# A change to a kernel

A Trainium2 kernel in raw Bass. Each change is traced through the code before it is run; then its result is given, and at the end why.

## The inputs

From the reference program:

~~~python
kernel_name = 'mk_gps_d1_gnn_r8_54e721'
~~~

The reference program's inputs, by name, type and shape:

~~~text
x: float32 [6250, 256]
src: int32 [100000]
dst: int32 [100000]
L0_gnn_Wq: float32 [256, 256]
L0_gnn_bq: float32 [256]
L0_gnn_Wk: float32 [256, 256]
L0_gnn_bk: float32 [256]
L0_gnn_Wv: float32 [256, 256]
L0_gnn_bv: float32 [256]
L0_gnn_Wskip: float32 [256, 256]
L0_gnn_bskip: float32 [256]
L0_gnn_ln1_g: float32 [256]
L0_gnn_ln1_b: float32 [256]
L0_gnn_W1: float32 [256, 1024]
L0_gnn_b1: float32 [1024]
L0_gnn_W2: float32 [1024, 256]
L0_gnn_b2: float32 [256]
L0_gnn_ln2_g: float32 [256]
L0_gnn_ln2_b: float32 [256]
L0_mix_Wqkv: float32 [256, 768]
L0_mix_Wout: float32 [256, 256]
L0_mix_gamma: float32 [256]
L0_ffn_router_w: float32 [8, 256]
L0_ffn_w1: float32 [8, 256, 256]
L0_ffn_b1: float32 [8, 256]
L0_ffn_w2: float32 [8, 256, 256]
L0_ffn_b2: float32 [8, 256]
~~~

## The kernel

This version passes the check below. Parts that the changes do not touch are left out, as marked.

~~~python
import concourse.bass as bass
from concourse import mybir
from contextlib import ExitStack
F32 = mybir.dt.float32
BF16 = mybir.dt.bfloat16
I32 = mybir.dt.int32
U32 = mybir.dt.uint32
ALU = mybir.AluOpType
ACT = mybir.ActivationFunctionType
AX = mybir.AxisListType.X
N, D = 6250, 256
E = 100000
P = 125
NT = N // P
EG = 2 * P
NG = E // EG
H, HD = 4, D // 4
# ... lines 18 to 22 left out
NGR = NT // 2
# ... lines 24 to 29 left out
SPC = 8
NCH = 57
NSTEP = NCH * SPC
T = 2 * SPC
R = H * T
VH = HD + 1
SLOT = H * VH
RING = 3
# ... lines 38 to 40 left out
def ds(start, size):
    return bass.ds(start, size)
def wait(eng, sem, value):
    if isinstance(value, int) and value <= 0:
        return
    eng.wait_ge(sem, value)
# ... lines 47 to 58 left out
def rsqrt_newton(dve, cnt, var, half, y, t):
    yi, ti = y.bitcast(I32), t.bitcast(I32)
    cnt.chain(dve.tensor_scalar(t, var, EPS, None, ALU.add))
    cnt.mark(dve.tensor_scalar(half, t, -0.5, None, ALU.mult))
    cnt.chain(dve.tensor_scalar(yi, ti, 1, None, ALU.arith_shift_right))
    cnt.chain(dve.tensor_scalar(yi, yi, -1, MAGIC, ALU.mult, ALU.add))
    for _ in range(3):
        cnt.chain(dve.tensor_tensor(t, y, y, ALU.mult))
        cnt.chain(dve.tensor_tensor(t, t, half, ALU.mult))
        cnt.chain(dve.scalar_tensor_tensor(y, t, 1.5, y, ALU.add, ALU.mult))
# ... lines 69 to 91 left out
class Consts:
    def __init__(self, ctx, nc):
# ... lines 94 to 99 left out
        self.slots = sb("slots", [P, NT + 1, SLOT])
        self.mixmat = sb("mixmat", [128, KC, D])
def node_phase(nc, c, x, w, kv_d, s1_d, qm_d):
    with ExitStack() as ctx:
# ... lines 104 to 113 left out
        kmix = sb("kmix", [P, NT, D])
        vmix = sb("vmix", [P, NT, KC, 129])
# ... lines 116 to 123 left out
        st = sb("st", [P, 6])
# ... lines 125 to 168 left out
        last_k = NT // 2 - 1
# ... lines 170 to 178 left out
        def _(sp):
# ... lines 180 to 184 left out
            def load(k, b):
                wait(sp, s_xn, 2 * k + b - 1 if not isinstance(k, int) or k else 0)
                sp.dma_start(xt[:, b, :], x[ds((2 * k + b) * P, P), :]).then_inc(s_x[b], 16)
            def store(k, b):
# ... lines 189 to 191 left out
                sp.dma_start(kv_d[ds(n * P, P), :], kv[:, b, :]).then_inc(s_kvo[b], 16)
                sp.dma_start(s1_d[ds(n * P, P), :], s1[:, b, :]).then_inc(s_s1o[b], 16)
                sp.wait_ge(s_qm, n + 1)
                sp.dma_start(qm_d[ds(n * P, P), :], qm[:, b, :]).then_inc(s_qmo[b], 16)
# ... lines 196 to 208 left out
            for s in (s_kvo, s_s1o, s_qmo):
                for b in range(2):
                    sp.wait_ge(s[b], 16 * (NT // 2))
        @block.vector
        def _(dve):
            def norm(k, b):
# ... lines 215 to 217 left out
                cnt.chain(dve.bn_stats(st[:, :], xt[:, b, :]))
                hold(dve, cell[:, :])
                cnt.chain(dve.bn_aggr(mv[:, :], st[:, :]))
# ... lines 221 to 228 left out
            def tile(k, b):
# ... lines 230 to 233 left out
                dve.tensor_tensor(c.slots[:, ds(n + 1, 1), 0:D].rearrange("p a d -> p (a d)"),
                                  pqk[0:P, 0:D], bias[:, 0, :], ALU.add)
                if again:
                    dve.wait_ge(s_kvo[b], 16 * k)
                dve.tensor_tensor(kv[:, b, 0:D], pqk[0:P, D:2 * D], bias[:, 1, :], ALU.add).then_inc(s_qk, 1)
                dve.wait_ge(s_g[1], n + 1)
                dve.tensor_tensor(kv[:, b, D:2 * D], pvs[0:P, 0:D], bias[:, 2, :], ALU.add)
# ... lines 241 to 243 left out
                dve.tensor_tensor(s1[:, b, :], pvs[0:P, D:2 * D], xnb[:, b, :], ALU.add).then_inc(s_vs, 1)
                if not (isinstance(k, int) and n == NT - 1):
# ... lines 246 to 260 left out
                cnt.chain(dve.tensor_reduce(hm[:, 1, :], e3, AX, ALU.add))
# ... lines 262 to 275 left out
            def shift(k, b):
                n = 2 * k + b
                wait(dve, s_cx, n - 1 if not isinstance(k, int) or k else 0)
                dve.tensor_tensor(ek[:, b, :], kmix[:, ds(n, 1), :].rearrange("p a d -> p (a d)"), mb[:, :],
                                  ALU.subtract).then_inc(s_ks, 1)
            tiles(dve, shift)
            dve.wait_ge(s_cx, NT)
# ... lines 283 to 292 left out
        def _(pool):
            pool.memset(vmix[:, :, :, 128:129], 1.0).then_inc(s_one, 1)
            pool.wait_ge(s_b, 64)
            def tile(k, b):
# ... lines 297 to 301 left out
                pool.tensor_tensor(xnb[:, b, :], xn[:, b, :], bias[:, 3, :], ALU.add).then_inc(s_xnb, 1)
# ... lines 303 to 310 left out
        def _(act):
            def tile(k, b):
# ... lines 313 to 316 left out
                act.activation(xnT[:, b, :, :], pT[:, 0:2 * P].rearrange("p (c n) -> p c n", c=KC),
                               ACT.Copy).then_inc(s_Tc, 1)
                act.wait_ge(s_eqr, n + 1)
                act.activation(eq[:, b, :], eq[:, b, :], ACT.Exp).then_inc(s_eq, 1)
                act.wait_ge(s_g[2], n + 1)
                act.activation(kmix[:, ds(n, 1), :].rearrange("p a d -> p (a d)"), pmqk[0:P, D:2 * D],
                               ACT.Copy).then_inc(s_km, 1)
                act.wait_ge(s_g[3], n + 1)
                act.activation(vmix[:, ds(n, 1), :, 0:128].rearrange("p a c d -> p (a c) d"),
                               pmv[0:P, 0:D].rearrange("p (c d) -> p c d", c=KC), ACT.Copy).then_inc(s_vm, 1)
            tiles(act, tile)
            def keyexp(k, b):
                act.wait_ge(s_ks, 2 * k + b + 1)
                act.activation(ek[:, b, :], ek[:, b, :], ACT.Exp).then_inc(s_ek, 1)
            tiles(act, keyexp)
        @block.tensor
        def _(pe):
            def turn(n, b):
                pe.wait_ge(s_xn, n + 1)
                wait(pe, s_Tc, n)
# ... lines 337 to 340 left out
            def project(n, b, g, out, weights, freed):
                for s in freed:
                    wait(pe, s, n)
# ... lines 344 to 346 left out
            def tile(k, b, turns=True):
# ... lines 348 to 350 left out
                project(n, b, 1, pvs[0:P, :], lambda cc: wg[:, cc, 2 * D:4 * D], [s_vs])
                if not (isinstance(k, int) and n == NT - 1):
                    turn(n + 1, 1 - b)
                project(n, b, 2, pmqk[0:P, :], lambda cc: wm[:, cc, 0:2 * D], [s_eqr, s_km])
                project(n, b, 3, pmv[0:P, 0:D], lambda cc: wm[:, cc, 2 * D:3 * D], [s_vm])
            pe.wait_ge(s_w, 16 * 6)
            turn(0, 0)
            tiles(pe, tile)
            pe.wait_ge(s_rm, NT)
            pe.wait_ge(s_Tc, NT)
            for cc in range(KC):
                t = pe.transpose(pT[:, cc * P:(cc + 1) * P], rmax[:, cc * 128:(cc + 1) * 128], c.ident[0:P, 0:P])
            t.then_inc(s_rT, 1)
            pe.wait_ge(s_mc, 1)
            pe.wait_ge(s_vm, NT)
            for cc in range(KC):
                t = pe.transpose(pmv[0:1, cc * 128:(cc + 1) * 128], mcol[:, cc:cc + 1], c.ident[:, :])
            t.then_inc(s_mrT, 1)
            pe.wait_ge(s_mr, 1)
            pe.wait_ge(s_vs, NT)
            pe.matmul(pvs[0:P, 0:D], c.ones[0:1, 0:P], mrow[:, :], start=True, stop=True).then_inc(s_mbT, 1)
            pe.wait_ge(s_one, 1)
            def context(k, b):
                n = 2 * k + b
                pe.wait_ge(s_ek, n + 1)
                for cc in range(KC):
                    m = pe.matmul(pcx[cc][:, 0:129], ek[:, b, cc * 128:(cc + 1) * 128],
                                  vmix[:, ds(n, 1), cc, :].rearrange("p a d -> p (a d)"),
                                  start=isinstance(k, int) and n == 0, stop=isinstance(k, int) and n == NT - 1)
                m.then_inc(s_cx, 1)
            tiles(pe, context)
            pe.wait_ge(s_cn, KC)
            for cc in range(KC):
                t = pe.transpose(pT[:, cc * 128:(cc + 1) * 128], cxn[:, cc, :], c.ident[:, :])
            t.then_inc(s_cT, 1)
            pe.wait_ge(s_cTc, 1)
            for cc in range(KC):
                m = pe.matmul(pqk[:, cc * D:(cc + 1) * D], cxT[:, cc, :], wo[:, cc, :], start=True, stop=True)
            m.then_inc(s_mm, 1)
class Chunk:
    def __init__(self, i, off):
        self.i, self.off = i, off
        self.c, self.ring, self.turn = RING * i + off, off % RING, i + off // RING
    def plus(self, k):
# ... lines 395 to 407 stand in the diff
        def sb(name, shape, dt=F32):
            return ctx.enter_context(nc.sbuf_tensor("e_" + name, shape, dt))
        self.src = sb("src", [P, 2 * NSTEP], I32)
        self.row = sb("row", [P, 2 * NSTEP])
        self.breaks = sb("breaks", [P, 2, 2 * NSTEP], BF16)
        self.mask = sb("mask", [P, 2 * NSTEP], BF16)
        self.keep = sb("keep", [P, NSTEP])
        self.tile = sb("tile", [1, NSTEP], I32)
def step_tables(nc, c, st, src, dst):
    with ExitStack() as ctx:
        def sb(name, shape, dt=F32):
            return ctx.enter_context(nc.sbuf_tensor("t_" + name, shape, dt))
        def sem(name):
            return ctx.enter_context(nc.semaphore("t_" + name))
        raw = sb("raw", [GP, 4, GC, EG], I32)
        val = sb("val", [GP, 4, GC, EG])
        thr = sb("thr", [GP, NT - 1])
        steps = sb("steps", [128, NSTEP])
        le = sb("le", [GP, GC, NT - 1])
        gid = sb("gid", [GP, GC])
        last = sb("last", [GP, GC])
        past = sb("past", [GP, GC, NSTEP])
        gq = sb("gq", [128, NSTEP])
        nq = sb("nq", [128, NSTEP])
        pick = sb("pick", [GP, GC, NSTEP])
        m2 = sb("m2", [P, 2, 2 * NSTEP])
        ps = [ctx.enter_context(nc.psum_tensor(f"t_ps{k}", [128, 512], F32)) for k in range(8)]
        s_set, s_in, s_io = sem("set"), sem("in"), sem("iota")
        s_v, s_past, s_cnt, s_pick, s_got = sem("link"), sem("past"), sem("cnt"), sem("pick"), sem("got")
        block = ctx.enter_context(nc.Block())
        @block.gpsimd
        def _(pool):
            pool.iota(gid[:, :], pattern=[[GP, GC]], base=0, channel_multiplier=1,
                      allow_small_or_imprecise_dtypes=True).then_inc(s_io, 1)
            pool.iota(steps[:, :], pattern=[[1, NSTEP]], base=0, channel_multiplier=0,
                      allow_small_or_imprecise_dtypes=True).then_inc(s_io, 1)
            pool.iota(thr[:, :], pattern=[[P, NT - 1]], base=P, channel_multiplier=0,
                      allow_small_or_imprecise_dtypes=True).then_inc(s_io, 1)
        @block.sync
        def _(sp):
            groups = dst.rearrange("(c g e) -> g c e", g=GP, e=EG)
            rows = dst.rearrange("(g e) -> g e", e=EG)
            sp.dma_start(raw[:, 0, :, :], groups).then_inc(s_in, 16)
# ... lines 451 to 461 left out
        def _(dve):
# ... lines 463 to 474 left out
            cnt.chain(dve.tensor_reduce(last[:, :], le[:, :, :], AX, ALU.add))
            cnt.chain(dve.tensor_tensor(last[:, :], last[:, :], gid[:, :], ALU.add))
# ... lines 477 to 488 left out
            for j in range(2):
                dve.tensor_copy(pair(st.src[:, :])[:, :, j], ps[2 + j][0:P, 0:NSTEP])
                cnt.mark(dve.scalar_tensor_tensor(pair(st.row[:, :])[:, :, j], nq[0:P, :], -float(P),
                                                  ps[j][0:P, 0:NSTEP], ALU.mult, ALU.add))
                for f in range(2):
                    dve.tensor_scalar(pair(st.breaks[:, f, :])[:, :, j], ps[4 + 2 * f + j][0:P, 0:NSTEP],
                                      NEG, None, ALU.mult)
            dve.wait_ge(s_v, cnt.at)
            cnt.mark(dve.tensor_scalar(m2[:, 0, :], st.row[:, :], 0.0, NEG, ALU.is_lt, ALU.mult))
            cnt.chain(dve.tensor_scalar(m2[:, 1, :], st.row[:, :], float(P - 1), NEG, ALU.is_gt, ALU.mult))
            dve.tensor_tensor(st.mask[:, :], m2[:, 0, :], m2[:, 1, :], ALU.add)
            cnt.chain(dve.tensor_scalar(nq[:, :], nq[:, :], float(NT - 1), None, ALU.min))
            dve.tensor_copy(st.tile[:, :], nq[0:1, :])
            dve.memset(st.keep[:, 0:1], 0.0)
            dve.tensor_tensor(st.keep[:, 1:NSTEP], nq[0:P, 1:NSTEP], nq[0:P, 0:NSTEP - 1], ALU.is_equal)
# ... lines 504 to 516 left out
def edge_phase(nc, c, st, kv_d):
    with ExitStack() as ctx:
# ... lines 519 to 524 left out
        kv = sb("kv", [P, RING, SPC, 2, 2 * D])
        idx = sb("idx", [P, RING, T], I32)
        oh = sb("oh", [P, RING, SPC, 2, P])
        ohT = sb("ohT", [P, 2, 2, P])
        prod = sb("prod", [P, 2, D])
        score = sb("score", [P, RING, H, T])
# ... lines 531 to 537 left out
        seg = sb("seg", [R, P])
        ex = sb("ex", [P, RING, H, T])
        row = sb("rows", [1, 6, H, T + 1])
        before = sb("before", [1, 2, H, T])
        fix = sb("fix", [1, 3, H])
        scale = sb("scale", [P, H])
# ... lines 544 to 555 left out
        exT = pX[0:P, 0:R]
        cinT = [pS[0:R, 500 + k:501 + k] for k in range(2)]
        growT = pX[0:P, 136:136 + H]
        RF0, RF1, RFO, RB0, RB1, RBO = range(6)
        s_gath = [[sem(f"rows_in{r}_{s}") for s in range(SPC)] for r in range(RING)]
        names = ("idx_staged", "gather_go", "onehot", "onehotT_psum", "onehotT", "query_rows", "prod", "scored",
                 "masked", "marks", "scoreT", "marksT", "fwd_own", "ends", "fwd_rows", "fwd_carry", "bwd_own",
                 "starts", "bwd_rows", "bwd_carry", "segmax", "shifted", "exped", "maxrow", "exT", "ex",
                 "fixarg", "fixexp", "fixrow", "fixcol", "scale", "rescaled", "weighted", "summed", "added", "link", "turn_go")
        S = {n: sem(n) for n in names}
        block = ctx.enter_context(nc.Block())
        @block.gpsimd
        def _(pool):
            def gather(k):
                for s in range(SPC):
                    free = (k.c - RING) * SPC + s + 1
                    if s == 0:
                        wait(pool, S["weighted"], free)
                        pool.tensor_copy(idx[:, k.ring, :], st.src[:, ds(k.c * T, T)]).then_inc(S["idx_staged"], 1)
                        pool.wait_ge(S["idx_staged"], k.c + 1)
                    else:
                        wait(pool, S["weighted"], free)
                    pool.sem_inc(S["gather_go"], 1)
                    for j in range(2):
                        pool.indirect_dma_start(
                            out=kv[:, k.ring, s, j, :], out_offset=None, in_=kv_d[:, :],
                            in_offset=bass.IndirectOffsetOnAxis(ap=idx[:, k.ring, 2 * s + j:2 * s + j + 1], axis=0)
                        ).then_inc(s_gath[k.ring][s], 16)
            for k in range(RING):
                gather(Chunk(0, k))
            with pool.Fori(1, NCH // RING) as i:
                for u in range(RING):
                    gather(Chunk(i, u))
        @block.vector
        def _(dve):
            cnt = Count(dve, S["link"])
            for a in (RF0, RF1, RB0, RB1):
                cnt.mark(dve.memset(row[:, a, :, :], NEG))
            dve.wait_ge(S["link"], cnt.at)
            def onehot(k, s):
                wait(dve, S["summed"], (k.c - RING) * SPC + s + 1)
                for j in range(2):
                    m = dve.tensor_scalar(oh[:, k.ring, s, j, :], c.iota[0:P, 0:P],
                                          st.row[:, ds((k.c * SPC + s) * 2 + j, 1)], None, ALU.is_equal)
                m.then_inc(S["onehot"], 1)
            def score_step(k, s):
# ... lines 602 to 607 stand in the diff
                dve.tensor_reduce(score[:, k.ring, :, 2 * s:2 * s + 2].rearrange("p h j -> p j h"),
                                  prod[:, :, :].rearrange("p j (h d) -> p j h d", h=H), AX, ALU.add
                                  ).then_inc(S["scored"], 1)
            def add_step(k, s, n):
                q = k.c * SPC + s
                wait(dve, S["added"], q)
                slot = c.slots[:, ds(n, 1), :].rearrange("p a v -> p (a v)")
                if s == 0 and k.within(1, NCH):
                    dve.wait_ge(S["scale"], k.c)
                    dve.tensor_tensor(slot.rearrange("p (h v) -> p h v", h=H), slot.rearrange("p (h v) -> p h v", h=H),
                                      scale[:, :].unsqueeze(2).broadcast_to([P, H, VH]),
                                      ALU.mult).then_inc(S["rescaled"], 1)
                    dve.wait_ge(S["rescaled"], k.c)
                dve.wait_ge(S["summed"], q + 1)
                dve.scalar_tensor_tensor(slot, slot, st.keep[:, ds(q, 1)], pa[s % 2][0:P, 0:SLOT],
                                         ALU.mult, ALU.add).then_inc(S["added"], 1)
            def softmax_stage(k, s):
                if s == 0:
                    dve.wait_ge(S["scored"], (k.c + 1) * SPC)
                    wait(dve, S["scoreT"], k.c)
                    dve.tensor_tensor(masked[:, :, :], score[:, k.ring, :, :],
                                      st.mask[:, ds(k.c * T, T)].unsqueeze(1).broadcast_to([P, H, T]),
                                      ALU.add).then_inc(S["masked"], 1)
                if s == 2:
                    dve.wait_ge(S["marksT"], k.c + 1)
                    dve.tensor_tensor_scan(fwd[:, :], marksT[:, 0, :], scoreT, NEG, ALU.add, ALU.max
                                           ).then_inc(S["fwd_own"], 1)
                if s == 3:
                    dve.wait_ge(S["ends"], k.c + 1)
                    if k.within(1, NCH):
                        dve.wait_ge(S["fwd_rows"], 3 * k.c)
                        dve.tensor_copy(row[:, RF1, :, 0], row[:, RFO, :, T])
                    dve.tensor_copy(row[:, RF1, :, 1:T + 1], rows3[:, 0, :, :])
                    dve.tensor_copy(row[:, RB0, :, 0:T], rows3[:, 2, :, :])
                    dve.tensor_copy(row[:, RF0, :, 1:T + 1], rows3[:, 1, :, :]).then_inc(S["fwd_rows"], 1)
                    dve.wait_ge(S["fwd_rows"], 3 * k.c + 1)
                    dve.tensor_tensor_scan(flat(RFO), flat(RF0), flat(RF1), NEG, ALU.add, ALU.max
                                           ).then_inc(S["fwd_rows"], 1)
                    dve.wait_ge(S["fwd_rows"], 3 * k.c + 2)
                    dve.tensor_copy(before[:, 0, :, :], row[:, RFO, :, 0:T]).then_inc(S["fwd_rows"], 1)
                if s == 4:
                    dve.wait_ge(S["fwd_carry"], k.c + 1)
                    dve.tensor_copy(carry_in[:, 0:1], cinT[0]).then_inc(S["segmax"], 1)
                    dve.wait_ge(S["segmax"], 4 * k.c + 1)
                    dve.tensor_tensor_scan(fwd[:, :], marksT[:, 0, :], scoreT, carry_in[:, 0:1], ALU.add, ALU.max
                                           ).then_inc(S["segmax"], 1)
                    dve.wait_ge(S["segmax"], 4 * k.c + 2)
                    dve.tensor_tensor_scan(bwd[:, ::-1], marksT[:, 1, ::-1], fwd[:, ::-1], NEG, ALU.add, ALU.max
                                           ).then_inc(S["bwd_own"], 1)
                if s == 5:
                    dve.wait_ge(S["starts"], k.c + 1)
                    dve.tensor_copy(row[:, RB1, :, 0:T], rowb).then_inc(S["bwd_rows"], 1)
                    dve.wait_ge(S["bwd_rows"], 3 * k.c + 1)
                    dve.tensor_tensor_scan(flat(RBO)[:, ::-1], flat(RB0)[:, ::-1], flat(RB1)[:, ::-1], NEG,
                                           ALU.add, ALU.max).then_inc(S["bwd_rows"], 1)
                    dve.wait_ge(S["bwd_rows"], 3 * k.c + 2)
                    dve.tensor_copy(before[:, 1, :, :], row[:, RBO, :, 1:T + 1]).then_inc(S["bwd_rows"], 1)
                if s == 6:
                    dve.wait_ge(S["bwd_carry"], k.c + 1)
                    dve.tensor_copy(carry_in[:, 1:2], cinT[1]).then_inc(S["segmax"], 1)
                    dve.wait_ge(S["segmax"], 4 * k.c + 3)
                    dve.tensor_tensor_scan(bwd[:, ::-1], marksT[:, 1, ::-1], fwd[:, ::-1], carry_in[:, 1:2],
                                           ALU.add, ALU.max).then_inc(S["segmax"], 1)
                    dve.wait_ge(S["segmax"], 4 * k.c + 4)
                    wait(dve, S["exT"], k.c)
                    dve.tensor_tensor(seg[:, :], scoreT, bwd[:, :], ALU.subtract).then_inc(S["shifted"], 1)
                if s == 7:
                    dve.wait_ge(S["maxrow"], k.c + 1)
                    wait(dve, S["fixexp"], k.c)
                    dve.tensor_tensor(fix[:, 0, :], row[:, RF1, :, 0], rowm[:, :, 0],
                                      ALU.subtract).then_inc(S["link"], 1)
                    dve.wait_ge(S["link"], k.c + 5)
                    dve.scalar_tensor_tensor(fix[:, 1, :], marks[0:1, 0, :, 0], 0.0, fix[:, 0, :],
                                             ALU.is_equal, ALU.mult).then_inc(S["fixarg"], 1)
            def flat(a):
                return row[:, a, :, :].rearrange("p h t -> p (h t)")
            def rescale_row(k):
                dve.wait_ge(S["fixexp"], k.c + 1)
                dve.tensor_scalar(fix[:, 2, :], fix[:, 2, :], -1.0, None, ALU.add).then_inc(S["fixrow"], 1)
            def rescale_col(k):
                dve.wait_ge(S["fixcol"], k.c)
                dve.tensor_scalar(scale[:, :], growT, 1.0, None, ALU.add).then_inc(S["scale"], 1)
# ... lines 690 to 712 stand in the diff
            def weight(k, s):
                q = k.c * SPC + s
                act.wait_ge(S["ex"], k.c + 1)
                wait(act, S["summed"], q - 1)
                w4 = wv[:, s % 2, :, :].rearrange("p j (h v) -> p j h v", h=H)
                for j in range(2):
                    for h in range(H):
                        act.activation(w4[:, j, h, 0:HD], kv[:, k.ring, s, j, D + h * HD:D + (h + 1) * HD],
                                       ACT.Copy, scale=ex[:, k.ring, h, 2 * s + j:2 * s + j + 1])
                act.activation(w4[:, :, :, HD], ex[:, k.ring, :, 2 * s:2 * s + 2].rearrange("p h j -> p j h"),
                               ACT.Copy).then_inc(S["weighted"], 1)
            def keep_onehotT(k, s):
                q = k.c * SPC + s
                act.wait_ge(S["onehotT_psum"], q + 1)
                wait(act, S["query_rows"], q - 1)
                act.activation(ohT[:, s % 2, :, :], ptv[s % 2], ACT.Copy).then_inc(S["onehotT"], 1)
            def softmax_stage(k, s):
                if s == 0:
                    wait(act, S["fixarg"], k.c)
                    wait(act, S["scoreT"], k.c)
                    act.activation(marks[:, :, :, :],
                                   st.breaks[:, :, ds(k.c * T, T)].unsqueeze(2).broadcast_to([P, 2, H, T]),
                                   ACT.Copy).then_inc(S["marks"], 1)
                if s == 1:
                    act.wait_ge(S["scoreT"], k.c + 1)
                    wait(act, S["shifted"], k.c)
                    for f in range(2):
# ... lines 740 to 763 stand in the diff
            chunk_bodies(act, body)
        @block.tensor
        def _(pe):
            def turn_onehot(k, s):
                q = k.c * SPC + s
                pe.wait_ge(S["onehot"], q + 1)
                wait(pe, S["onehotT"], q - 1)
                for j in range(2):
                    m = pe.transpose(ptv[s % 2][:, j, :], oh[:, k.ring, s, j, :], c.ident[0:P, 0:P])
                m.then_inc(S["onehotT_psum"], 1)
            def query_rows(k, s, n):
                q = k.c * SPC + s
                pe.wait_ge(S["onehotT"], q + 1)
                wait(pe, S["prod"], q - 1)
                for j in range(2):
                    m = pe.matmul(pq[s % 2][0:P, j * D:(j + 1) * D], ohT[:, s % 2, j, :],
                                  c.slots[:, ds(n + 1, 1), 0:D].rearrange("p a d -> p (a d)"), start=True, stop=True)
                m.then_inc(S["query_rows"], 1)
            def sum_step(k, s):
                q = k.c * SPC + s
                pe.wait_ge(S["weighted"], q + 1)
                wait(pe, S["added"], q - 1)
                for j in range(2):
                    m = pe.matmul(pa[s % 2][0:P, 0:SLOT], oh[:, k.ring, s, j, :], wv[:, s % 2, j, :],
                                  start=j == 0, stop=j == 1)
# ... lines 789 to 795 stand in the diff
                    wait(pe, S["marksT"], k.c)
                    pe.sem_inc(S["turn_go"], 1)
                    pe.transpose(scoreT, masked[:, :, :].rearrange("p h t -> p (h t)"), c.ident[0:P, 0:P])
                    for f in range(2):
# ... lines 800 to 854 stand in the diff
        self.i, self.b, self.turn = 2 * k + off, off % 2, k + off // 2
    def minus(self, n):
        g = Group(0, 0)
        g.i, g.b, g.turn = self.i - n, (self.b - n) % 2, None
        return g
    def within(self, low, high):
        return not isinstance(self.i, int) or low <= self.i < high
def group_bodies(eng, body):
    for g in range(3):
        body(Group(0, g))
    with eng.Fori(1, (NGR - 3) // 2) as k:
        body(Group(k, 1))
        body(Group(k, 2))
    for g in range(NGR - 2, NGR + 1):
        body(Group((NGR - 3) // 2, g - (NGR - 3)))
def dense_phase(nc, c, w, s1_d, qm_d, out):
    with ExitStack() as ctx:
        def sb(name, shape, dt=F32):
            return ctx.enter_context(nc.sbuf_tensor("d_" + name, shape, dt))
        def ps(name):
            return ctx.enter_context(nc.psum_tensor("d_" + name, [128, 512], F32))
        def sem(name):
            return ctx.enter_context(nc.semaphore("d_" + name))
        W1, W2 = sb("W1", [128, KC, FF]), sb("W2", [128, NF, D])
        We1, We2 = sb("We1", [128, NE, KC, D]), sb("We2", [128, NE, KC, D])
        bf1, be1 = sb("bf1", [128, NF]), sb("be1", [128, NE, KC])
        be2 = sb("be2", [NE, D])
        wr, wrT = sb("wr", [NE, D]), sb("wrT", [128, KC, NE])
        rows = sb("rows", [P, 6, D])
        LG1, LB1, FB2, LG2, LB2, GAM = range(6)
        s1, qm, xt = (sb(n, [P, 2, 2, D]) for n in ("s1", "qm", "xt"))
        r, h, hb, mix, tok = (sb(n, [P, 2, D]) for n in ("r", "h", "hb", "mix", "tok"))
        acc = sb("acc", [P, 2, 2, D])
        qT, hT = (sb(n, [128, KC, 2 * P]) for n in ("qT", "hT"))
        tokT = sb("tokT", [128, 2, KC, 2 * P])
        fT = sb("fT", [128, NF, 2 * P])
        eT = sb("eT", [128, 2, KC, 2 * P])
        den = sb("den", [P, 2, 2, H])
        st, mv, nw = sb("st", [P, 2, 6]), sb("mv", [P, 2, 2]), sb("nw", [P, 3, 2])
        pr = sb("pr", [P, 2, NE])
        pm = sb("pm", [P, 4, 2])
        top = sb("top", [P, 2, 8])
        topi = sb("topi", [P, 2, 8], U32)
        topf = sb("topf", [P, 2, 2])
# ... lines 899 to 904 left out
        py = [ps(f"py{b}") for b in range(2)]
# ... lines 906 to 913 left out
        S = {n: sem(n) for n in names}
# ... lines 915 to 922 left out
        def _(sp):
            def load(g):
                two = slice(None)
                for dst, src, s, used, count in ((s1, s1_d, s_s1, "h", g.i - 1), (qm, qm_d, s_qm, "qT_psum", g.i - 1),
                                                 (xt, w["x"], s_x, "mixx", 2 * (g.i - 1))):
                    wait(sp, S[used], count)
                    sp.dma_start(dst[:, g.b, :, :],
                                 src[ds(g.i * (2 * P), 2 * P), :].rearrange("(t p) d -> p t d", p=P)).then_inc(s[g.b], 16)
            def store(g):
                sp.wait_ge(S["acc"], (g.i + 1) * ACC_STEPS)
                sp.dma_start(out[ds(g.i * (2 * P), 2 * P), :].rearrange("(t p) d -> p t d", p=P),
# ... lines 934 to 950 left out
            def body(g):
                if g.within(1, NGR - 1):
                    load(Group2(g))
                if g.within(1, NGR + 1):
# ... lines 955 to 963 left out
        def _(pool):
            pool.wait_ge(s_c, 16 * NSMALL)
            def body(g):
                if not g.within(0, NGR):
                    return
                pool.wait_ge(S["h"], g.i + 1)
                wait(pool, S["r2"], g.i)
                pool.tensor_tensor(hb[:, :, :], h[:, :, :], bcast(FB2), ALU.add).then_inc(S["hb"], 1)
# ... lines 972 to 975 left out
                pool.tensor_tensor(mix[:, :, :], mix[:, :, :], xt[:, g.b, :, :], ALU.add).then_inc(S["mixx"], 1)
            group_bodies(pool, body)
        @block.vector
        def _(dve):
            def norm(cnt, src, dst, last, sem_last):
                for t in range(2):
                    at = cnt.mark(dve.bn_stats(st[:, t, :], src[:, t, :]))
                dve.wait_ge(S["link"], at)
                for t in range(2):
                    if t == 0:
                        hold(dve, cell[:, :])
                    cnt.mark(dve.bn_aggr(mv[:, t, :], st[:, t, :]))
# ... lines 988 to 997 left out
            def hidden_state(g, cnt):
                slot = c.slots[:, ds(2 * g.i, 2), :].rearrange("p t (h v) -> p t h v", h=H)
                cnt.chain(dve.tensor_scalar(den[:, 0, :, :], slot[:, :, :, HD], 1e-16, None, ALU.add))
                cnt.chain(dve.reciprocal(den[:, 1, :, :], den[:, 0, :, :]))
                r4 = r[:, :, :].rearrange("p t (h v) -> p t h v", h=H)
                for t in range(2):
                    cnt.mark(dve.tensor_tensor(r4[:, t], slot[:, t, :, 0:HD],
                                               den[:, 1, t, :].unsqueeze(2).broadcast_to([P, H, HD]), ALU.mult))
                dve.wait_ge(S["link"], cnt.at)
                dve.wait_ge(s_s1[g.b], 16 * g.turn + 16)
                cnt.chain(dve.tensor_tensor(r[:, :, :], r[:, :, :], s1[:, g.b, :, :], ALU.add))
# ... lines 1009 to 1016 left out
                dve.tensor_tensor(h[:, :, :], h[:, :, :], bcast(LB1), ALU.add).then_inc(S["h"], 1)
# ... lines 1018 to 1020 left out
            def tokens(g, cnt):
                dve.wait_ge(S["ffn"], g.i + 1)
                dve.wait_ge(S["hb"], g.i + 1)
                dve.tensor_tensor(r[:, :, :], pair(pw), hb[:, :, :], ALU.add).then_inc(S["r2"], 1)
# ... lines 1025 to 1029 left out
                cnt.chain(dve.tensor_tensor(r[:, :, :], r[:, :, :], bcast(LB2), ALU.add))
                dve.wait_ge(S["mixx"], 2 * g.i + 2)
                cnt.chain(dve.tensor_tensor(r[:, :, :], r[:, :, :], mix[:, :, :], ALU.add))
                norm(cnt, r, tok, None, S["tok"])
                dve.wait_ge(S["tok"], g.i + 1)
                if g.within(2, NGR):
                    dve.wait_ge(s_out[g.b], 16 * g.turn)
                dve.tensor_tensor(acc[:, g.b, :, :], r[:, :, :], tok[:, :, :], ALU.add).then_inc(S["accinit"], 1)
            def route(g, cnt):
# ... lines 1039 to 1044 left out
                cnt.chain(dve.tensor_reduce(pm[:, 1, :], pr[:, :, :], AX, ALU.add))
# ... lines 1046 to 1057 left out
                cnt.chain(dve.tensor_tensor(pm[:, 3, :], top[:, :, 0], top[:, :, 1], ALU.add))
# ... lines 1059 to 1067 left out
                dve.tensor_tensor(comb[:, g.b, :, :], hit[:, 0, :, :], hit[:, 1, :, :], ALU.add).then_inc(S["comb"], 1)
            def accumulate(m, e):
# ... lines 1070 to 1072 left out
                if e == NE:
                    dve.wait_ge(S["acc"], m.i * ACC_STEPS + e)
                    dve.tensor_tensor(acc[:, m.b, :, :], acc[:, m.b, :, :], p, ALU.add).then_inc(S["acc"], 1)
# ... lines 1076 to 1081 left out
                for t in range(2):
                    last = dve.scalar_tensor_tensor(acc[:, m.b, t, :], p[:, t, :], comb[:, m.b, t, e:e + 1],
                                                    acc[:, m.b, t, :], ALU.mult, ALU.add)
                last.then_inc(S["acc"], 1)
            def body(g):
                cnt = Count(dve, S["link"], g.i * BODY_LINKS)
                here, before = g.within(0, NGR), g.within(1, NGR + 1)
# ... lines 1089 to 1109 left out
        def _(act):
            act.wait_ge(s_c, 16 * NSMALL)
            def body(g):
                here, before = g.within(0, NGR), g.within(1, NGR + 1)
                m = g.minus(1)
                hid = Count(act, S["gelu"], hidden_base(g))
                def turned(src, dst, psum, made):
                    act.wait_ge(S[psum], g.i + 1)
                    act.activation(dst, src[:, 0:4 * P].rearrange("p (c n) -> p c n", c=KC), ACT.Copy).then_inc(S[made], 1)
# ... lines 1119 to 1123 left out
                def expert(e):
                    y = m.i * (NE + 1) + e
                    wait(act, S["y"], y - 1)
# ... lines 1127 to 1133 left out
                if here:
                    turned(pT[1], hT[:, :, :], "hT_psum", "hT")
                    wait(act, S["ffn"], g.i)
                    for f in range(NF):
                        gelu(fT[:, f, :], bf1[:, f:f + 1])
                if before:
                    act.wait_ge(S["combT_psum"], m.i + 1)
                    wait(act, S["y"], m.i * (NE + 1))
                    act.activation(combT[:, :], pl[0:NE, 2 * P:4 * P], ACT.Copy).then_inc(S["combT"], 1)
                    for e in range(2, NE):
                        expert(e)
                if here:
                    turned(pT[0], tokT[:, g.b, :, :], "tokT_psum", "tokT")
                    act.wait_ge(S["logit_shift"], g.i + 1)
                    act.activation(pr[:, :, :], pr[:, :, :], ACT.Exp).then_inc(S["logit_exp"], 1)
            group_bodies(act, body)
        @block.tensor
        def _(pe):
# ... lines 1152 to 1157 left out
            def body(g):
                here, before = g.within(0, NGR), g.within(1, NGR + 1)
# ... lines 1160 to 1168 left out
                def hidden(weights, acts):
                    wait(pe, S["gelu"], hid.at - 1)
# ... lines 1171 to 1178 left out
                def expert_down(e, gelus):
                    y = m.i * (NE + 1) + e
                    wait(pe, S["acc"], y - 1)
# ... lines 1182 to 1187 left out
                if here:
                    pe.wait_ge(s_qm[g.b], 16 * g.turn + 16)
                    wait(pe, S["tokT"], g.i)
# ... lines 1191 to 1201 left out
                if here:
                    pe.wait_ge(S["qT"], g.i + 1)
                    wait(pe, S["r2"], g.i)
# ... lines 1205 to 1211 left out
                if here:
                    pe.wait_ge(S["h"], g.i + 1)
                    wait(pe, S["hT"], g.i)
# ... lines 1215 to 1225 left out
                if before:
# ... lines 1227 to 1233 left out
                    wait(pe, S["acc"], m.i * (NE + 1) + NE - 1)
# ... lines 1235 to 1252 left out
def build(nc, w, out):
# ... lines 1254 to 1256 left out
    with ExitStack() as ctx:
# ... lines 1258 to 1260 left out
        with ExitStack() as ectx:
            st = Steps(ectx, nc)
            step_tables(nc, c, st, w["src"], w["dst"])
            edge_phase(nc, c, st, kv_d)
# ... lines 1265 to 1280 left out
~~~

## The check

Each version is built for the chip and then run in the instruction-level simulator with its race detector on. The run must end, and the outputs must be finite and agree with the reference within bounds. A version can fail by a data race, a semaphore race, a deadlock, NaN or inf, wrong values, a read of memory that it has not written, or a refusal by the build. The simulator fills memory that was never written with NaN and refuses most reads of bytes that still belong to an earlier tile.

## Change 1, to the kernel above

~~~diff
--- before.py
+++ after.py
@@ -395,13 +395,16 @@
         return Chunk(self.i, self.off + k)
     def within(self, low, high):
         return not isinstance(self.c, int) or low <= self.c < high
+    def step(self, s):
+        k = self.plus(s // SPC)
+        return (k, s % SPC) if k.within(0, NCH) else None
 def chunk_bodies(eng, body):
     for c in range(-1, RING):
         body(Chunk(0, c))
     with eng.Fori(1, NCH // RING - 1) as i:
         for u in range(RING):
             body(Chunk(i, u))
-    for c in range(NCH - RING, NCH + 1):
+    for c in range(NCH - RING, NCH + 2):
         body(Chunk(NCH // RING - 1, c - (NCH - RING)))
 class Steps:
     def __init__(self, ctx, nc):
@@ -602,6 +605,7 @@
                 q = k.c * SPC + s
                 dve.wait_ge(S["query_rows"], q + 1)
                 dve.wait_ge(s_gath[k.ring][s], 32 * k.turn + 32)
+                wait(dve, S["scored"], q)
                 dve.tensor_tensor(prod[:, :, :], pq[s % 2][0:P, :].rearrange("p (j d) -> p j d", j=2),
                                   kv[:, k.ring, s, :, 0:D], ALU.mult).then_inc(S["prod"], 1)
                 dve.wait_ge(S["prod"], q + 1)
@@ -690,23 +694,23 @@
             def body(k):
                 nxt, prv = k.plus(1), k.plus(-1)
                 for s in range(SPC):
-                    adds = prv.within(0, NCH)
-                    if adds:
-                        n = dve.value_load(st.tile[0:1, ds(prv.c * SPC + s, 1)], min_val=0, max_val=NT - 1)
-                    if adds and s == 0 and prv.within(1, NCH):
+                    add = prv.step(s - 3)
+                    if add:
+                        n = dve.value_load(st.tile[0:1, ds(add[0].c * SPC + add[1], 1)], min_val=0, max_val=NT - 1)
+                    if s == 1 and prv.within(1, NCH):
                         rescale_row(prv)
-                    after = nxt if s + 1 < SPC else nxt.plus(1)
-                    if after.within(0, NCH):
-                        onehot(after, (s + 1) % SPC)
+                    if nxt.step(s - 1):
+                        score_step(*nxt.step(s - 1))
+                    if nxt.step(s + 3):
+                        onehot(*nxt.step(s + 3))
+                    if add:
+                        add_step(*add, n)
+                    if s == 2 and prv.within(1, NCH):
+                        rescale_col(prv)
                     if k.within(0, NCH):
                         softmax_stage(k, s)
-                    if nxt.within(0, NCH):
-                        score_step(nxt, s)
-                    if adds and s == 0 and prv.within(1, NCH):
-                        rescale_col(prv)
-                    if adds:
-                        add_step(prv, s, n)
-            onehot(Chunk(0, 0), 0)
+            for s in range(3):
+                onehot(Chunk(0, 0), s)
             chunk_bodies(dve, body)
         @block.scalar
         def _(act):
@@ -740,24 +744,27 @@
                         m = act.activation(marksT[:, f, :], marksP[:, f, :], ACT.Copy,
                                            accum_out=mark_sum[:, f:f + 1])
                     m.then_inc(S["marksT"], 1)
-                if s == 6:
-                    act.wait_ge(S["shifted"], k.c + 1)
-                    act.activation(seg[:, :], seg[:, :], ACT.Exp, scale=HD ** -0.5).then_inc(S["exped"], 1)
-                if s == 7:
-                    act.wait_ge(S["exT"], k.c + 1)
-                    act.activation(ex[:, k.ring, :, :].rearrange("p h t -> p (h t)"), exT, ACT.Copy
-                                   ).then_inc(S["ex"], 1)
-                    act.wait_ge(S["fixarg"], k.c + 1)
-                    wait(act, S["fixcol"], k.c - 1)
-                    act.activation(fix[:, 2, :], fix[:, 1, :], ACT.Exp, scale=HD ** -0.5).then_inc(S["fixexp"], 1)
+            def softmax_exp(k):
+                act.wait_ge(S["shifted"], k.c + 1)
+                act.activation(seg[:, :], seg[:, :], ACT.Exp, scale=HD ** -0.5).then_inc(S["exped"], 1)
+            def softmax_kept(k):
+                act.wait_ge(S["exT"], k.c + 1)
+                act.activation(ex[:, k.ring, :, :].rearrange("p h t -> p (h t)"), exT, ACT.Copy
+                               ).then_inc(S["ex"], 1)
+                act.wait_ge(S["fixarg"], k.c + 1)
+                wait(act, S["fixcol"], k.c - 1)
+                act.activation(fix[:, 2, :], fix[:, 1, :], ACT.Exp, scale=HD ** -0.5).then_inc(S["fixexp"], 1)
             def body(k):
                 nxt, prv = k.plus(1), k.plus(-1)
                 for s in range(SPC):
-                    after = nxt if s + 1 < SPC else nxt.plus(1)
-                    if after.within(0, NCH):
-                        keep_onehotT(after, (s + 1) % SPC)
-                    if prv.within(0, NCH):
-                        weight(prv, s)
+                    if s == SPC - 1 and k.within(0, NCH):
+                        softmax_exp(k)
+                    if nxt.step(s + 1):
+                        keep_onehotT(*nxt.step(s + 1))
+                    if prv.step(s - 1):
+                        weight(*prv.step(s - 1))
+                    if s == 0 and prv.within(0, NCH):
+                        softmax_kept(prv)
                     if k.within(0, NCH):
                         softmax_stage(k, s)
             keep_onehotT(Chunk(0, 0), 0)
@@ -789,7 +796,7 @@
                 m.then_inc(S["summed"], 1)
             idR = c.ident[0:R, 0:R]
             def softmax_stage(k, s):
-                if s == 0:
+                if s == 1:
                     pe.wait_ge(S["masked"], k.c + 1)
                     pe.wait_ge(S["marks"], k.c + 1)
                     wait(pe, S["shifted"], k.c)
@@ -800,55 +807,57 @@
                         m = pe.transpose(marksP[:, f, :], marks[:, f, :, :].rearrange("p h t -> p (h t)"),
                                          c.ident[0:P, 0:P])
                     m.then_inc(S["scoreT"], 1)
-                if s == 2:
+                if s == 3:
                     pe.wait_ge(S["fwd_own"], k.c + 1)
                     pe.wait_ge(S["marksT"], k.c + 1)
                     pe.sem_inc(S["turn_go"], 1)
                     for a, col in enumerate((fwd[:, P - 1:P], mark_sum[:, 0:1], mark_sum[:, 1:2])):
                         m = pe.transpose(pR[:, a * R:(a + 1) * R], col, idR)
                     m.then_inc(S["ends"], 1)
-                if s == 3:
+                if s == 4:
                     pe.wait_ge(S["fwd_rows"], 3 * k.c + 3)
                     pe.sem_inc(S["turn_go"], 1)
                     pe.transpose(cinT[0], before[:, 0, :, :].rearrange("p h t -> p (h t)"), c.ident[0:1, 0:1]).then_inc(S["fwd_carry"], 1)
-                if s == 4:
+                if s == 5:
                     pe.wait_ge(S["bwd_own"], k.c + 1)
                     pe.sem_inc(S["turn_go"], 1)
                     pe.transpose(pR[:, 3 * R:4 * R], bwd[:, 0:1], idR).then_inc(S["starts"], 1)
-                if s == 5:
+                if s == 6:
                     pe.wait_ge(S["bwd_rows"], 3 * k.c + 3)
                     pe.sem_inc(S["turn_go"], 1)
                     pe.transpose(cinT[1], before[:, 1, :, :].rearrange("p h t -> p (h t)"), c.ident[0:1, 0:1]).then_inc(S["bwd_carry"], 1)
-                if s == 6:
+                if s == 7:
                     pe.wait_ge(S["shifted"], k.c + 1)
                     wait(pe, S["fixarg"], k.c)
                     pe.sem_inc(S["turn_go"], 1)
                     pe.transpose(pR[:, 4 * R:5 * R], bwd[:, 0:1], idR).then_inc(S["maxrow"], 1)
-                if s == 7:
-                    pe.wait_ge(S["exped"], k.c + 1)
-                    wait(pe, S["ex"], k.c)
-                    pe.sem_inc(S["turn_go"], 1)
-                    pe.transpose(exT, seg[:, :], idR).then_inc(S["exT"], 1)
+            def exp_back(k):
+                pe.wait_ge(S["exped"], k.c + 1)
+                wait(pe, S["ex"], k.c)
+                pe.sem_inc(S["turn_go"], 1)
+                pe.transpose(exT, seg[:, :], idR).then_inc(S["exT"], 1)
             def body(k):
                 nxt, prv = k.plus(1), k.plus(-1)
                 for s in range(SPC):
                     if nxt.within(0, NCH):
                         n = pe.value_load(st.tile[0:1, ds(nxt.c * SPC + s, 1)], min_val=0, max_val=NT - 1)
-                    if s == 0 and prv.within(1, NCH):
+                    if s == 0 and prv.within(0, NCH):
+                        exp_back(prv)
+                    if s == 2 and prv.within(1, NCH):
                         pe.wait_ge(S["fixrow"], prv.c)
                         wait(pe, S["scale"], prv.c - 1)
                         pe.matmul(growT, oh[0:1, prv.ring, 0, 0, :], fix[:, 2, :], start=True, stop=True
                                   ).then_inc(S["fixcol"], 1)
-                    after = nxt if s + 1 < SPC else nxt.plus(1)
-                    if after.within(0, NCH):
-                        turn_onehot(after, (s + 1) % SPC)
+                    if k.within(0, NCH):
+                        softmax_stage(k, s)
+                    if nxt.step(s + 2):
+                        turn_onehot(*nxt.step(s + 2))
                     if nxt.within(0, NCH):
                         query_rows(nxt, s, n)
-                    if prv.within(0, NCH):
-                        sum_step(prv, s)
-                    if k.within(0, NCH):
-                        softmax_stage(k, s)
-            turn_onehot(Chunk(0, 0), 0)
+                    if prv.step(s - 2):
+                        sum_step(*prv.step(s - 2))
+            for s in range(2):
+                turn_onehot(Chunk(0, 0), s)
             chunk_bodies(pe, body)
 class Group:
     def __init__(self, k, off):
~~~

### Trace

1. Hunks in order.
 - `Chunk.step(s)` added; `chunk_bodies` tail now runs c = 54..58 (was 54..57).
 - DVE `score_step`: new `wait(dve, S["scored"], q)` before the write of `prod`.
 - DVE body: adds lag by 3 steps, scores by 1, onehots lead by 3; `rescale_row` at s=1, `rescale_col` at s=2; prologue makes three onehots.
 - ACT: `softmax_exp(k)` at s=7, `softmax_kept(prv)` at s=0 after `weight`; `weight` lags by 1; `keep_onehotT` still leads by 1.
 - PE: softmax stages one step later; `exp_back(prv)` at s=0; growT matmul at s=2; `turn_onehot` leads by 2; `sum_step` lags by 2; prologue turns two.

2. `step` arithmetic. `prv.step(-3)`: `-3 // 8 = -1`, `-3 % 8 = 5`, so chunk prv-1, step 5. `nxt.step(s+3)` at s=5 gives chunk nxt+1, step 0. In the Fori, `within` uses `self.c` not int, so it is always true. Loop i runs 1..17 (NCH//RING - 1 = 18, exclusive), c = 3..53. Lowest chunk reached is prv-1 = 1, highest nxt+1 = 55. Both lie in 0..56. Negative off: `off % RING` and `i + off // RING` give proper ring and turn. `plus` adds to off, so body offset 0 gives off -2: ring 1, turn i-1; c = 3i-2, ring 1. That agrees.

3. Coverage. Adds: body c at s handles global step 8(c-1)+s-3. Starting at body -1 nothing is negative-valid; the last add, step 455, needs c=57, s=2 → 450-2... 8·56+s-3 = 455 gives s=10, so body 58, s=2. The tail reaches 58, closing the count. Scores: 8(c+1)+s-1; step 0 at body -1, s=1. Onehots: 8(c+1)+s+3; step 3 at body -1, s=0, with 0..2 in the prologue. Turns: step 2 at body -1, s=0, with 0,1 in the prologue. keepT: step 1 at body -1, s=0. Weight: 8(c-1)+s-1; sum: 8(c-1)+s-2. `query_rows` unchanged. All run once.

4. Body 58 with unguarded pieces: prv = 57, `within(0,57)` false, so no exp_back or kept. k=57: softmax stages skipped; `softmax_exp` guarded. `within(1,NCH)` for rescale at prv=56 runs in body 57. Counts hold.

5. Does the rescale land before the right add? `add_step` with s==0 of chunk c runs in body c+1 at s=3, and waits `scale >= c`. `rescale_col(prv)` runs at body s=2 after the add; order s=2 before s=3 holds. `rescale_row` at s=1 waits fixexp ≥ prv.c+1, from ACT `softmax_kept(prv)` at s=0. PE growT at s=2 waits fixrow ≥ prv.c. `scale[:, :]` overwritten at body c+1, s=2; the earlier reader was the rescale of chunk c-1 in body c, s=3, on DVE, followed by `wait_ge(rescaled, c-1)`. That read is complete.

6. `fix[:, 2, :]` is written by ACT at body c+1, s=0 with `wait(fixcol, k.c - 1)`. fixcol is incremented once per chunk from 1, so fixcol c-1 means chunk c-1's matmul is done. For chunk 0 the exp writes too; chunk 1's exp writes fix2 with no pending reader. DVE's fixrow write for c-1 precedes its matmul. Closed.

7. `fix[:,0/1]`: DVE stage 7 of chunk k waits fixexp ≥ k.c, given by ACT at body k, s=0 by kept(prv). It is earlier, so no cycle. The `link` wait is k.c+5 after 4 memsets; unchanged.

8. `row[RF1,:,0]` and `rowm`: stage 7 DVE waits maxrow ≥ k.c+1, PE stage at s=7. Within step 7 PE runs softmax before its turn, sum. The maxrow transpose needs shifted from DVE stage 6. Fine. `maxrow` writes pR 4R:5R; `wait(fixarg, k.c)` protects it.

9. PSUM banks. pX holds exT, growT and by name perhaps marks; pR and the bank layout are in lines left out (544 to 555). exT is pX[0:96?]: R = H·T = 64, so exT is cols 0:64 and growT cols 136:140 of one bank. PE exp_back(c) writes pX at body c+1, s=0. The growT(c-1) reader is DVE `rescale_col(c-1)` in body c, s=2; is it ordered before exp_back(c)? exp_back waits exped(c), from ACT after shifted(c), from DVE stage 6 of body c, later in the same queue than rescale_col at s=2. DVE semaphore waits between them (stage waits on segmax, whose producers follow rescale_col in FIFO) leave it complete. Then growT(c) matmul in body c+1, s=2 against ACT's read of exT(c): matmul waits fixrow(c), made after fixexp(c), issued on ACT after the exT read; and ACT is strict FIFO, with `act.wait_ge(fixarg)` between. Does fixexp ≥ c+1 imply the exT copy is complete? Queue order; the old code carried the same pair, and the strict FIFO supports it.

10. pS holds cinT at cols 500, 501, rows 0:64, and scoreT by the code's shape. What follows in bank order? scoreT(k) at PE s=1 waits masked, marks, shifted(k-1). The `masked` wait came from DVE stage 0 of k after all of k-1's DVE reads. marksP's reader ACT and writer PE: marksP(k) overwrite needs ACT's accumulate of marksP(k-1) complete. The printed `wait(pe, S["marksT"], k.c)` supplies it.

11. What else shares pX or pS: ACT stage 1 reads marksP while PE writes `ends` etc.; ends waits marksT. PE's cinT[0] write at s=4 into pS with DVE reading scoreT: last scoreT reader before is the fwd_own scan, ordered by fwd_rows. cinT[1] at s=6: readers of scoreT in stage 4 precede bwd_own. Closed. starts at s=5 into pR: DVE readers of rows3 finished before fwd_rows 3k+3, which s=4 awaited. ends(k) into pR at s=3: the prior reader of rowm(k-1) is the fix subtract, followed by link wait; fwd_own(k) follows. Closed.

12. exT read by ACT versus marksP(k+1) if marksP lies in pX (136 offset = 64+72 does not decide it). Now exp_back(c) is PE body c+1, s=0, and scores/marks of c+1 are at s=1. ACT reads exT(c) at body c+1, s=0 in `softmax_kept`, then `softmax_stage(k,0)` writes marks. PE s=1 waits `marks >= k.c+1`, issued on ACT after kept(prv). So the exT read precedes. And exp_back(c) write against ACT's marksP(c) read: exped follows it. growT(c) at PE s=2 of body c+1, versus ACT's read of marksP(c+1) in ACT stage 1 of body c+1: formerly growT(c) was at PE s=0, before scoreT/marks of c+1 at s=7-shifted order. Now marksP(c+1) is written at PE s=1 and read by ACT at stage 1, while PE at s=2 writes growT. Is it ordered? The growT matmul waits `fixrow >= prv.c` and `scale` only; fixrow needs fixexp(c), from ACT s=0. ACT's marksP read follows scoreT(c+1). If marksP shares growT's bank, the bank is read by ACT while PE writes it. Next, DVE `rescale_col(c)` reads growT at s=2, against ACT's read as well.

13. Where marksP lies: cols for marksP are 2·P = 250 with [R, 2, P]. scoreT takes 125 in a bank; pS's 500,501 cinT columns fit scoreT 0:125 plus marksP up to 375, with 500 clear of both. The choice of 500 on pS fits three or four P-wide slots there, 4·125 = 500. growT's 136 clears exT 0:64 or 0:128 of something. The definitions stand in the left-out lines. If marksP is in pS, PE's pS write of cinT[0] comes after ends, which waits marksT. Note ACT reading marksP while DVE scans scoreT: `dve.wait_ge(marksT)` precedes the scan, consistent with a shared pS bank and marksP there. Suspicion not confirmed.

14. pR and pX: could pR share pX? pR uses 5R = 320 columns on partition 0; growT at 136 would overlap a pR starting at 0, and 140+320 = 460 ≤ 512 would fit. Eight banks are pq×2, pa×2, pt×2, pS, pX: that counts eight already, so pR must share one. If pR is at pX 140 or 192 onward, PE growT(c) at s=2, DVE growT read, and pR accesses matter: ends(c+1) at PE s=3 writes pR after waiting fwd_own(c+1), DVE stage 2, issued after rescale_col at s=2 with the add between. DVE body order: rescale_col, then softmax_stage(2), so fwd_own follows. growT write at s=2 against DVE's pR read of rowm(c): fixarg(c) → fixexp → fixrow. exp_back(c) at body c+1, s=0 against DVE's read of rowm(c) in stage 7 of body c: exp_back waits exped(c) and ex(c-1) only. Formerly exp_back(s=7) had the same waits, after maxrow. DVE reads rowm after maxrow(c), and PE then writes exT with no wait on fixarg(c). In the old PE order, exp_back's waits at s=7 were exped and ex alone too, though DVE order there had onehot between. The `turn_go` increments do not wait. So with pR in pX the old code would race alike, unless other waits intervened: old between maxrow (end of s=6) and exp_back (end of s=7) stood turn, query_rows and sum at s=7, of which sum waited weighted(q) and added(q-2), and query_rows waited prod(q-2). None reached DVE stage 7. So pR lies elsewhere, perhaps with pt (`ptv` is a view), on 250 of 512 columns.

15. If pR is in a pt bank, 250+320 = 570 exceeds 512. In a pa bank, SLOT = 260, and 260+320 = 580 exceeds too. pt0 and pt1 as one bank: 2·250 = 500 fits, freeing a bank for pR. But PE then writes ptv[1] while ACT reads ptv[0] in that bank; `turn_onehot` waits only onehotT ≥ q-1, so the second of consecutive turns would collide. Formerly turn(q) followed ACT's keep(q-1)? Old PE order: turn(q+1), query_rows(q), where query waits onehotT(q+1 count) — so ACT's read of q-1 was done before turn(q), only through query_rows order. Old turn(q+1) came before query_rows(q), with keep(q) unordered. So pt is not one shared bank, unless the old code raced. pT in pq's bank is full (512 columns). pS with pR: 500+ taken. So pR's placement stays open: it may be rows of pS between 375 and 500 only if small. scoreT 125 could sit in pX instead at 140 up to 265.

16. Tiles in SBUF. `kv` reuse: gather waits weighted free; ACT weights after kept. Gather overwrites columns read by DVE score: weighted(q) follows ex, follows scored of the chunk. `oh` reuse: onehot(q) waits summed ≥ q-23; growT's matmul reads oh[0:1, ring, 0, 0] of chunk c at body c+1, s=2, on PE. oh for chunk c+3, step 0 is written at DVE body c+1+... : nxt+1 = c+3 → body c+1, s=5, waiting summed ≥ 8c+1. sum of 8c+0 is on PE at body c+1, s=2, after growT in that step. PE matmuls complete in program order, so summed covers it. DVE also waited fixcol at s=2. Closed. Deadlock check: at s=5 DVE needs that sum, from PE s=2, needing weighted(8c), ACT body c+1, s=1. Reachable.

17. Cycle check at mid body. DVE s=0: score(step 8(c+1)-1) needs query_rows from PE body k-1, s=7. DVE s=0 onehot needs summed of global 8(k+1)+3-24 = 8(k-2)-5: far past. add(8(k-1)-3) needs sum in PE body k, s=-1, i.e. body k-1, s=7. stage 0 masks. PE s=0 exp_back(k-1) needs ACT exp at body k-1, s=7, needing DVE stage 6. PE s=7 query needs prod(q-2), q = 8(k+1)+7: score at lag 1 means prod of q-2 is DVE s=6, while PE s=7. Its own wait for onehotT(q): keepT at ACT s=6, turn PE s=5. turn(q+2) at s waits onehotT of q: ACT s-1. sum(s-2) waits added count q-1, i.e. step two back: DVE at s-1. DVE stage s waits PE transposes: stage 2 marksT (ACT s=1, PE s=1), stage 3 ends (PE s=3 needs DVE stage 2), PE before its own sums. stage 7 maxrow PE s=7 needs shifted and fixarg(k-1). DVE s=2 rescale_col needs fixcol, PE s=2, needs fixrow DVE s=1, needs ACT kept s=0, needs exT and fixarg of k-1. No cycle. ACT s=1 marks stage waits scoreT PE s=1; ACT keepT(s+1) at s=1 needs turn at PE s=0. ACT weight(s-1) waits summed q-1 = steps through q-2: PE s-1. Fine.

18. Hazards on ex, masked and score. ex(ring) rewritten three chunks later; weight of chunk c, step 7 is ACT body c+2, s=0, before kept(c+1), another slot. score ring: chunk k+1 step 7 is scored at DVE body k+1, s=0, before stage 0, whose wait is `(k.c+1)*SPC`. Closed. masked waits scoreT(k-1). `seg`: DVE stage 6 writes after exT(k-1). `marks`: ACT stage 0 write waits fixarg(k-1). Head-of-slot: query for chunk start reads slots of tile n while adds write them; columns 0:D of slot n+1 against whole slot n (0:260). Query(q) reads slot n(q)+1; add writes slot n' ≤ n(q). Distinct, since the tile is nondecreasing. Lag 3 only increases separation.

19. `prod`: the new wait `scored >= q` orders reduce(q-1) before overwrite; scored counts are single-producer. DVE keep/row registers: value_load n at body top used three calls later; unaffected. pa[s%2]: sum waits added of q-2. pq: query waits prod(q-2). `before[:,0]` rewritten after the previous transpose's carry wait.

20. Forecast. The riskiest new access is the growT matmul, moved from PE s=0 to s=2, into a bank whose other mates, if any, lie in left-out lines; for exT it is closed by fixrow following fixexp, and for the chain of k by fwd_own following rescale_col. An open item is marksP's bank against growT, where no printed line shows sharing and the 500-column offset in pS suggests otherwise. Counts, coverage and waits hold, so a pass is the likelier forecast, with a bank or ordering race as the rest.

Verdict before the run: it passes the check (chance of passing: 74 in 100).

### Result

The version passed the check.

## Why change 1 passed

A near version failed with a data race:

~~~text
RaceCondition: Single-core race (core 0)
WRITE(e_prod) without proper synchronization with prior op READ(e_prod) which is DVE instruction #1420, but this WRITE is only synchronized with DVE instructions through #1419.
Prior Instruction I-1692 : DVE TensorReduce wait:S[e_prod]>=1 out=[dt.float32@e_score_set:[[192, 125], [1, 2], [16, 4]]] in=[dt.float32@e_prod_set:[[512, 125], [64, 8], [1, 64]]] op=AluOpType.add axis=AxisListType.X  update:S[e_scored]++1
[cut]
~~~

From that version to this one:

~~~diff
--- before.py
+++ after.py
@@ -606,4 +606,5 @@
                 dve.wait_ge(S["query_rows"], q + 1)
                 dve.wait_ge(s_gath[k.ring][s], 32 * k.turn + 32)
+                wait(dve, S["scored"], q)
                 dve.tensor_tensor(prod[:, :, :], pq[s % 2][0:P, :].rearrange("p (j d) -> p j d", j=2),
                                   kv[:, k.ring, s, :, 0:D], ALU.mult).then_inc(S["prod"], 1)
~~~

`prod` is a single buffer. `score_step` writes it, and `dve.tensor_reduce` reads it right after, raising `S["scored"]`. The next call's multiply must not overwrite it before that read ends. The calls' own waits, `query_rows` and `s_gath`, name no reduce.

Before the change, an indirect chain covered it. PE ran `turn_onehot` of step q+1 before `query_rows` of step q, and that turn waited for `onehot` q+1. DVE issued that onehot after the reduce of q-1, so `query_rows >= q + 1` implied the reduce had finished.

The change breaks this chain. PE now turns only q+2 before querying q. DVE issues `onehot` q+2 one body step before `score_step` q-1, and `onehot` q+3 just after it. `query_rows` of q thus no longer proves the reduce of q-1.

`wait(dve, S["scored"], q)` restores it: one increment per step means q signals cover reduces 0 to q-1.

The near version differs by that line alone. Its message names WRITE(e_prod) against READ(e_prod) by DVE #1420, with synchronization only through #1419. I-1692 waits for `S[e_prod]>=1`, so it is likely the reduce of step 0 and the write that of step 1. The rule, from the message, is that DVE queue order alone does not order a write after an earlier read. Harm on the chip without the line: not run.

The trace in hindsight. The forecast was right. Step 19 has the right line (`scored >= q` orders the reduce of q-1), but not why the reorder made it necessary. Step 20 ranks growT as riskiest instead.

False steps:
- Step 3: "needs c=57, s=2 → 450-2". Step 455 is added at c=58, s=2; c=57, s=2 gives 447.
- Step 12: "at s=7-shifted order". The old scoreT stage ran at s=0, after growT in the same step.
- Step 14: "with the add between". In the new DVE body `add_step` comes before `rescale_col`; nothing stands between `rescale_col` and `softmax_stage`.
- Step 15: "ACT's read of q-1 was done before turn(q)". Only the read of q-2 was; `query_rows` q-1 came after turn q.
- Step 17: "8(k+1)+3-24 = 8(k-2)-5". It equals 8(k-2)+3.

Steps 12 to 15 guess at bank placement from left-out lines. The pass shows no reported conflict there; it does not reveal the layout.

To carry over. When steps of a software pipeline are reordered or given a longer lead, find for each single-buffered scratch tile which wait proved its last same-engine read finished, and check whether that proof ran through a producer whose lead changed.
